# A change to a kernel

A Trainium2 kernel in raw Bass. Each change is traced through the code before it is run; then its result is given, and at the end why.

## The inputs

From the reference program:

~~~python
kernel_name = 'mk_metaformer_d2_conv_nhwc96_4aa879'
~~~

The reference program's inputs, by name, type and shape:

~~~text
x: float32 [16, 64, 64, 96]
L0_conv_W1: float32 [384, 96]
L0_conv_b1: float32 [384]
L0_conv_W2: float32 [96, 384]
L0_conv_b2: float32 [96]
L0_conv_coef: float32 [384, 3]
L0_ffn_W1: float32 [384, 96]
L0_ffn_b1: float32 [384]
L0_ffn_W2: float32 [96, 384]
L0_ffn_b2: float32 [96]
L1_conv_W_in: float32 [384, 96]
L1_conv_conv_w: float32 [192, 3]
L1_conv_conv_b: float32 [192]
L1_conv_W_x: float32 [38, 192]
L1_conv_W_dt: float32 [192, 6]
L1_conv_b_dt: float32 [192]
L1_conv_A_log: float32 [192, 16]
L1_conv_D: float32 [192]
L1_conv_W_out: float32 [96, 192]
L1_ffn_W1: float32 [384, 96]
L1_ffn_b1: float32 [384]
L1_ffn_W2: float32 [96, 384]
L1_ffn_b2: float32 [96]
~~~

## The kernel

This version passes the check below. Parts that the changes do not touch are left out, as marked.

~~~python
from contextlib import ExitStack
import concourse.bass as bass
from concourse import mybir
F32 = mybir.dt.float32
F16 = mybir.dt.float16
BF16 = mybir.dt.bfloat16
E5M2 = mybir.dt.float8e5
ACT = mybir.ActivationFunctionType
ALU = mybir.AluOpType
AX_X = mybir.AxisListType.X
SIDE = 64
C = 96
# ... lines 13 to 15 left out
BANK = 512
GRID = 100
class Chain:
    def __init__(self, eng, sem):
        self.eng, self.sem, self.base, self.n = eng, sem, 0, 0
# ... lines 21 to 39 left out
def conv_layer(nc, x, x_out, w, consts):
# ... lines 41 to 44 left out
    GROUPS = GRID // GC
# ... lines 46 to 49 left out
    ROWS = SIDE // PIECES
# ... lines 51 to 55 left out
    with ExitStack() as ctx:
        def sb(name, shape, dt=F32):
            return ctx.enter_context(nc.sbuf_tensor("conv_" + name, shape, dt))
        def sem(name):
            return ctx.enter_context(nc.semaphore("conv_" + name))
        ps = ctx.enter_context(nc.psum_tensor("conv_ps", [128, 8, BANK], F32))
# ... lines 62 to 99 left out
        normed_ready = sem("normed_ready")
# ... lines 101 to 147 left out
        def _(dve):
# ... lines 149 to 166 left out
            def rows_of(p):
                return slice(p * ROWS, (p + 1) * ROWS)
            def centre(b, p):
                rows = rows_of(p)
# ... lines 171 to 177 left out
            def variance(b, p):
                rows = rows_of(p)
                dve.wait_ge(squared, b * PIECES + p + 1)
                v.tensor_reduce(var_sums[:, rows], squares[:, rows, :], AX_X, ALU.add).then_inc(varied, 1)
            def scale(b, p):
                rows = rows_of(p)
# ... lines 184 to 241 left out
        def _(act):
            s_ = nc.scalar
            for k in (1, 2, 3, 4, 6):
                act.sem_inc(emptied[k], 1)
            def square_of(b, p):
                rows = slice(p * ROWS, (p + 1) * ROWS)
                act.wait_ge(centred, b * PIECES + p + 1)
                s_.activation(squares[:, rows, :], normed[:, rows, :], ACT.Square).then_inc(squared, 1)
            def root_of(b, p):
                rows = slice(p * ROWS, (p + 1) * ROWS)
                act.wait_ge(varied, b * PIECES + p + 1)
                s_.activation(stds[:, rows], var_sums[:, rows], ACT.Sqrt, bias=eps[:, 0:1],
                              scale=1.0 / C).then_inc(rooted, 1)
# ... lines 255 to 262 left out
            def pair(b, q, first=False):
# ... lines 264 to 311 left out
        def _(pe):
# ... lines 313 to 334 left out
            def mix(b, q, odd):
                pe.wait_ge(emptied[4], nth(b, 4, q * 2 + odd) + 2)
                pe.wait_ge(emptied[5 + odd], nth(b, 5 + odd, q) + 1)
                for i in range(GC):
                    at = ps[0:GRID, 5 + odd, i * C:(i + 1) * C]
# ... lines 340 to 344 left out
            with pe.Fori(0, images) as b:
# ... lines 346 to 364 left out
                last = GROUPS // 2 - 1
# ... lines 366 to 386 left out
def quantized_mlp(nc, name, x, x_out, w, ident_dram):
# ... lines 388 to 390 left out
    GROUPS = tokens // GROUP
    EPS = 1e-5
    U = 8
# ... lines 394 to 397 left out
    with ExitStack() as ctx:
        def sb(label, shape, dt=F32):
            return ctx.enter_context(nc.sbuf_tensor(f"{name}_{label}", shape, dt))
        def sem(label):
            return ctx.enter_context(nc.semaphore(f"{name}_{label}"))
        ps = ctx.enter_context(nc.psum_tensor(f"{name}_ps", [128, 8, BANK], F32))
# ... lines 404 to 425 left out
        ident = sb("ident", [128, 128])
        eps = sb("eps", [128, 1])
        weights_loaded = sem("weights_loaded")
        weights_ready = sem("weights_ready")
# ... lines 430 to 433 left out
        normed_ready = sem("normed_ready")
# ... lines 435 to 442 left out
        result_ready = sem("result_ready")
# ... lines 444 to 456 left out
        def _(sp):
# ... lines 458 to 477 left out
            last = GROUPS - U
# ... lines 479 to 489 left out
        def _(dve):
# ... lines 491 to 496 left out
            v.tensor_copy(w2_q[:], w2_f[:], saturate=False).then_inc(weights_ready, 1)
# ... lines 498 to 500 left out
            v.tensor_copy(b2_q[:], b2_8[:]).then_inc(weights_ready, 1)
# ... lines 502 to 512 left out
            def normalize(q, k):
                g, s = q * U + k, k % U
                dve.wait_ge(stds_ready, g + 1)
                own.done(v.reciprocal(rstds[:], stds[:, s % 2, :]))
                for i in range(PER):
                    ins = v.tensor_scalar(normed[:, s % 2, i, :], tok[:, s, i, :], moments[:, s % 2, i, 0:1],
                                          rstds[:, i:i + 1], ALU.subtract, ALU.mult)
                    own.mark(ins) if i < PER - 1 else ins.then_inc(normed_ready, 1)
# ... lines 521 to 543 left out
        def _(act):
            s_ = nc.scalar
            def root(q, k):
                g, s = q * U + k, k % U
                act.wait_ge(moments_ready, g + 1)
                s_.activation(stds[:, s % 2, :], moments[:, s % 2, :, 1], ACT.Sqrt, bias=eps[:, 0:1]).then_inc(stds_ready, 1)
            def to_h16(q, k, j):
# ... lines 551 to 554 left out
                s_.copy(h_16[:, k % 2, j, :], ps[:, H_BANK + j, :]).then_inc(h16_ready, 1)
            def quantize(q, k):
                s = k % U
                s_.activation(x_q[:, s % 2, :], ps[0:C, T_BANK + s % 2, :], ACT.Copy, saturate=False).then_inc(xq_ready, 1)
# ... lines 559 to 582 left out
        def _(pool):
            def add(q, k):
                g, s = q * U + k, k % U
                pool.wait_ge(o16_ready, g + 1 + SEED)
                pool.wait_ge(result_ready, g + 1)
                nc.gpsimd.tensor_tensor(y_16[:, s % 2, :, :], o_16[:, s % 2, :, :],
                                        b2_q[:].unsqueeze(1).to_broadcast([128, PER, C]), ALU.add).then_inc(y16_ready, 1)
                pool.wait_ge(y16_ready, g + 1 + SEED)
                nc.gpsimd.tensor_tensor(tok[:, s, :, :], tok[:, s, :, :], y_16[:, s % 2, :, :],
                                        ALU.add).then_inc(result_ready, 1)
            pool.sem_inc(result_ready, SEED)
            pool.sem_inc(y16_ready, SEED)
            pool.wait_ge(weights_ready, 3)
# ... lines 596 to 599 left out
        def _(pe):
            t = nc.tensor
            def transpose(q, k):
                s = k % U
                for i in range(PER):
                    ins = t.transpose(ps[0:C, T_BANK + s % 2, i * 128:(i + 1) * 128], normed[:, s % 2, i, :], ident[:])
                ins.then_inc(transposed, 1)
            def first(q, k):
# ... lines 608 to 619 left out
            pe.wait_ge(weights_ready, 3)
            pe.wait_ge(normed_ready, 1)
            transpose(0, 0)
            def step(q, k, g):
                at = q * U + k
                if has(g, 0):
                    pe.wait_ge(xq_ready, at + 1)
                    if g != 0:
                        pe.wait_ge(h16_ready, at * HB)
                if has(g, 2):
                    pe.wait_ge(hq_ready, at - 1 + SEED)
                if has(g, -1):
                    pe.wait_ge(normed_ready, at + 2)
                    transpose(q, k + 1)
                if has(g, 0):
                    first(q, k)
                if has(g, 2):
                    if g is not None and g >= GROUPS:
# ... lines 638 to 644 stand in the diff
    CHUNKS = TOKENS // T
    PER = T // 128
    D = 192
    JB = D // 64
    N = 16
    R = 6
    TAPS = 3
    HALO = TAPS - 1
    EPS = 1e-6
# ... lines 654 to 661 stand in the diff
    out_c = x_out.rearrange("b h w c -> (b h w) c").rearrange("(g p i) c -> g p i c", p=128, i=PER)
    with ExitStack() as ctx:
        def sb(label, shape, dt=F32):
            return ctx.enter_context(nc.sbuf_tensor(f"mamba_{label}", shape, dt))
        def sem(label):
            return ctx.enter_context(nc.semaphore(f"mamba_{label}"))
        ps = ctx.enter_context(nc.psum_tensor("mamba_ps", [128, 8, BANK], F32))
        B_BANK, DECAY_BANK, BANK_7 = 3, 4, 7
# ... lines 670 to 679 left out
        u_t = sb("u_t", [C, 2, HALO + T])
        u_tail = sb("u_tail", [C, 2, 2, HALO])
        raw = sb("raw", [128, 2, JB, T])
# ... lines 683 to 711 stand in the diff
        w_dt = sb("w_dt", [4 * N + 2 * R, JB, 128])
        b_dt = sb("b_dt", [128, JB])
# ... lines 714 to 721 left out
        weights_ready = sem("weights_ready")
# ... lines 723 to 731 left out
        normed_ready = sem("normed_ready")
# ... lines 733 to 736 left out
        raw_read = sem("raw_read")
        xc_ready = sem("xc_ready")
# ... lines 739 to 763 stand in the diff
        gated_ready = sem("gated_ready")
        projected = sem("projected")
        result_ready = sem("result_ready")
        settled = sem("settled")
        loads = []
        for b in range(2):
            on = slice(64 * b, 64 * b + 64)
            wx = w["w_x_t"].rearrange("(j k) o -> k j o", k=64)
            loads += [(w_x[on, :, 16 * b:16 * b + N], wx[:, :, R:R + N]),
# ... lines 773 to 777 left out
                      (a_log[on, :, :], w["a_log"].rearrange("(j k) n -> k j n", k=64)),
                      (conv_b[on, :], w["conv_b"].rearrange("(j k) -> k j", k=64)),
# ... lines 780 to 787 stand in the diff
            return (n % CHUNKS + CHUNKS - 1) // CHUNKS
        def over_chunks(eng, body, tail=1):
            body(0, True, False)
            with eng.Fori(1, COUNT - tail) as n:
                body(n, False, False)
            for n in range(COUNT - tail, COUNT):
# ... lines 794 to 796 left out
        def wait_past(eng, sem, value):
            if not isinstance(value, int) or value > 0:
                eng.wait_ge(sem, value)
        def settle(eng):
            eng.sem_inc(settled, 1)
        def spread_of(m, b, what):
            return spread[:, bass.ds(m % 2, 1), b, what, :, :].rearrange("p s j t -> p (s j) t")
        @block.sync
        def _(sp):
# ... lines 806 to 814 left out
            def store(n):
                sp.wait_ge(result_ready, n * 2 + 2 + SEED)
# ... lines 817 to 831 stand in the diff
                        sp.dma_start(spread[64 * q:64 * q + 64, bass.ds(m % 2, 1), b, :, j, :]
                                     .rearrange("p s a t -> p (s a) t"),
                                     raw[64 * b:64 * b + 64, :, j, :]).then_inc(spread_loaded, 16)
# ... lines 835 to 862 stand in the diff
                        sp.wait_ge(tokens_loaded, (n + SLOTS - 1) * 32)
                        load(n + SLOTS - 1)
            over_chunks(sp, body, 3)
            store(COUNT - 1)
            sp.wait_ge(stored, 32 * COUNT)
        @block.vector
        def _(dve):
# ... lines 870 to 872 left out
            v.memset(carry[:, 0, :, :], 0.0).then_inc(cleared, 1)
            v.memset(u_tail[:, 0, :, :], 0.0).then_inc(cleared, 1)
            v.memset(u_t[:, :, T:T + HALO], 0.0).then_inc(cleared, 1)
# ... lines 876 to 882 stand in the diff
                v.tensor_tensor(w_taps[:, k, :], w_in[:, 0:D], conv_w[:, k, :], ALU.mult).then_inc(weights_ready, 1)
            dve.wait_ge(a_ready, 1)
            for q in range(2):
# ... lines 886 to 892 stand in the diff
                dve.wait_ge(tokens_loaded, (m + 1) * 32)
# ... lines 894 to 901 left out
            def inflow_of(n, i):
                u = n * N + i
# ... lines 904 to 922 stand in the diff
                v.tensor_tensor(gated[:], ps[:, 0:JB, :], slot(gate, n, 2).rearrange("p s j t -> p (s j) t"),
                                ALU.mult).then_inc(gated_ready, 1)
            def to_result(n, half):
                dve.wait_ge(projected, n * 2 + half + 1)
                out = slot(tok, n, SLOTS)[:, :, :, 2 * half:2 * half + 2, :].rearrange("p s b i c -> p (s b) i c")
# ... lines 928 to 934 stand in the diff
                for i in range(N):
                    if i < N - 1:
# ... lines 937 to 950 stand in the diff
            for half in range(2):
                to_result(COUNT - 1, half)
        @block.scalar
        def _(act):
# ... lines 955 to 961 stand in the diff
                act.wait_ge(log_var_ready, m + 1)
                s_.activation(guess[:], log_var[:], ACT.Exp, scale=-0.5).then_inc(guess_ready, 1)
            def normalize(m):
                act.wait_ge(rstds_ready, m + 1)
                wait_past(act, transposed, m * 2)
                settle(act)
                tokens = slot(tok, m, SLOTS).rearrange("p s b i c -> p (s b i) c")
                for i in range(2 * PER):
                    ins = s_.activation(normed[:].rearrange("p b i c -> p (b i) c")[:, i, :], tokens[:, i, :],
                                        ACT.Identity, bias=shift[:, i:i + 1], scale=rstds[:, i:i + 1])
                ins.then_inc(normed_ready, 1)
            def to_u(m, b):
                act.wait_ge(transposed, m * 2 + b + 1)
                if b == 0:
                    s_.copy(u_tail[:, 1, :, :], u_t[:, :, T:T + HALO]).then_inc(tail_saved, 1)
                    act.wait_ge(tail_saved, m + 1)
                    s_.copy(u_t[:, :, 0:HALO], u_tail[:, bass.ds(fresh(m), 1), :, :].rearrange("c s b h -> c (s b) h"))
                s_.copy(u_t[:, b, HALO:HALO + T].rearrange("c (p i) -> c i p", i=PER),
                        ps[0:C, BANK_7, :].rearrange("c (i p) -> c i p", i=PER)).then_inc(u_ready[b], 1)
            def to_raw(m, at):
                act.wait_ge(raw_summed, m * 2 * JB + at + 1)
                k = IN_ORDER[at]
                bias = conv_b[:, k:k + 1] if k < JB else 0.0
# ... lines 985 to 990 stand in the diff
                nc.scalar.preload_act_table_set("natural_log_exp_and_others")
# ... lines 992 to 1015 stand in the diff
                    act.wait_ge(spread_loaded, (n + 1) * REPS * 16)
                for j in range(JB):
                    if j != 1:
                        wait_past(act, state_ready, (u - 1) * JB + max(2, j + 1))
                        settle(act)
# ... lines 1021 to 1024 left out
            guess_root(0)
            normalize(0)
            to_u(0, 0)
            to_u(0, 1)
            for k in range(2 * JB):
# ... lines 1030 to 1066 stand in the diff
            g_ = nc.gpsimd
            g_.memset(ones[:], 1.0).then_inc(newton_ready, 1)
            pool.wait_ge(newton_ready, 1)
            def variances(m):
                pool.wait_ge(moments_ready, m + 1)
                settle(pool)
                g_.tensor_scalar(var_eps[:], moments[:, :, 1], 1.0, EPS, ALU.mult, ALU.add).then_inc(var_ready, 1)
            def refine(m):
                pool.wait_ge(guess_ready, m + 1)
                steps = m * 5 + 1
                g_.tensor_tensor(newton[:], guess[:], guess[:], ALU.mult).then_inc(newton_ready, 1)
                pool.wait_ge(newton_ready, steps + 1)
                g_.tensor_tensor(newton[:], newton[:], var_eps[:], ALU.mult).then_inc(newton_ready, 1)
                pool.wait_ge(newton_ready, steps + 2)
                settle(pool)
                g_.tensor_scalar(newton[:], newton[:], 0.5, -1.5, ALU.mult, ALU.add).then_inc(newton_ready, 1)
                pool.wait_ge(newton_ready, steps + 3)
                g_.tensor_tensor(newton[:], newton[:], guess[:], ALU.mult).then_inc(newton_ready, 1)
                pool.wait_ge(newton_ready, steps + 4)
# ... lines 1086 to 1163 stand in the diff
                    ins = t.transpose(ps[0:C, BANK_7, i * 128:(i + 1) * 128], normed[:, b, i, :], ident[:])
                ins.then_inc(transposed, 1)
            def project_in(m, at):
                k = IN_ORDER[at]
                if at == 0:
                    pe.wait_ge(u_ready[0], m + 1)
                    pe.wait_ge(u_ready[1], m + 1)
                else:
                    pe.wait_ge(raw_read, m * 2 * JB + at)
                j = k % JB
                for b in range(2):
                    rows = slice(64 * b, 64 * b + 64)
                    if k < JB:
                        for tap in range(TAPS):
                            ins = t.matmul(ps[rows, BANK_7, :], w_taps[:, tap, j * 64:(j + 1) * 64],
                                           u_t[:, b, tap:tap + T], start=tap == 0, stop=tap == TAPS - 1)
                    else:
# ... lines 1181 to 1191 stand in the diff
                ins.then_inc(dbc_summed, 1)
            def project_v(m, j):
                if j == 0:
                    pe.wait_ge(dbc_ready, m + 1)
                else:
# ... lines 1197 to 1222 stand in the diff
                    for j in range(JB):
                        ins = t.matmul(ps[:, BANK_7, i * 2 * C:(i + 1) * 2 * C],
                                       gated[:, j, :].rearrange("d (p i) -> d i p", i=PER)[:, 2 * half + i, :],
                                       w_out[:, j, :], start=j == 0, stop=j == JB - 1)
                ins.then_inc(projected, 1)
            for b in range(2):
# ... lines 1229 to 1277 stand in the diff
            project_out(COUNT - 1, 1)
def kernel(**inputs):
    import numpy as np
# ... lines 1281 to 1284 left out
    def given(name, a):
        a = np.ascontiguousarray(a)
        arrays["in_" + name] = a
        return nc.dram_tensor("in_" + name, a.shape, mybir.dt.from_np(a.dtype), kind="ExternalInput").ap()
# ... lines 1289 to 1300 left out
    def mlp(layer):
        a = {k: np.asarray(inputs[f"L{layer}_ffn_{k}"]) for k in ("W1", "b1", "W2", "b2")}
        return {"w1_t": given(f"mlp{layer}_w1_t", a["W1"].T), "b1": given(f"mlp{layer}_b1", a["b1"]),
                "w2_t": given(f"mlp{layer}_w2_t", a["W2"].T), "b2": given(f"mlp{layer}_b2", a["b2"])}
    mlps = mlp(0), mlp(1)
    names = {"w_in_t": "W_in", "conv_w_t": "conv_w", "w_x_t": "W_x", "w_dt_t": "W_dt", "w_out_t": "W_out",
             "conv_b": "conv_b", "b_dt": "b_dt", "a_log": "A_log", "d": "D"}
    mamba = {}
# ... lines 1309 to 1325 stand in the diff
~~~

## The check

Each version is built for the chip and then run in the instruction-level simulator with its race detector on. The run must end, and the outputs must be finite and agree with the reference within bounds. A version can fail by a data race, a semaphore race, a deadlock, NaN or inf, wrong values, a read of memory that it has not written, or a refusal by the build. The simulator fills memory that was never written with NaN and refuses most reads of bytes that still belong to an earlier tile.

## Change 1, to the kernel above

~~~diff
--- before.py
+++ after.py
@@ -638,7 +638,7 @@
                         pe.wait_ge(o16_ready, g - 3 + SEED)
                     second(q, k - 2)
             over_steps(pe, step)
-def mamba_layer(nc, x, x_out, w, ident_dram, select_dram, c_rows):
+def mamba_layer(nc, x, x_out, w, ident_dram, bc_rows):
     images = x.shape[0]
     PAIRS = images // 2
     T = BANK
@@ -654,8 +654,9 @@
     COUNT = PAIRS * CHUNKS
     SLOTS = 4
     IN_ORDER = (0, 3, 1, 4, 2, 5)
-    PARTS = 4
+    STATES = 8
     C_SLOTS = 4
+    DVE_J = 2
     REPS = 4 * JB
     SEED = 2
     x_c = x.rearrange("b h w c -> (b h w) c").rearrange("(g p i) c -> g p i c", p=128, i=PER)
@@ -683,29 +684,23 @@
         xc = sb("xc", [128, JB, T])
         gate = sb("gate", [128, 2, JB, T])
         dbc = sb("dbc", [4 * N + 2 * R, T])
-        rest = sb("rest", [2 * N, T])
-        mid = sb("mid", [2 * N, T], BF16)
-        b_parts = sb("b_parts", [6 * N, 2, T], BF16)
         pos = raw[:, 0, :, :]
         e = raw[:, 1, :, :]
         logs = sb("logs", [128, JB, T])
         back = sb("back", [128, JB, T])
         spread = sb("spread", [128, 2, 2, 2, JB, T])
         inflow = sb("inflow", [128, 2, JB, T])
-        state = sb("state", [128, 2, JB, T])
-        select_f = state[0:6 * N, :, :, :].rearrange("p a j t -> p (a j t)")[:, 0:N * 128].rearrange(
-            "p (n k) -> p n k", n=N)
+        state = sb("state", [128, STATES, JB, T])
+        conv_w = state[0:C, 0, :, :].rearrange("p j t -> p (j t)")[:, 0:TAPS * D].rearrange("p (k d) -> p k d", k=TAPS)
+        b_all = sb("b_all", [128, C_SLOTS, T])
         c_all = sb("c_all", [128, C_SLOTS, T])
-        part = sb("part", [128, PARTS, JB, T])
         gated = sb("gated", [128, JB, T])
         carry = sb("carry", [128, 2, N, JB])
         ones = sb("ones", [128, JB])
         ident = sb("ident", [128, 128])
         fold = sb("fold", [128, 64])
         d_diag = sb("d_diag", [128, JB, 128])
-        select = sb("select", [6 * N, N, 128], BF16)
         w_in = sb("w_in", [C, 2 * D])
-        conv_w = sb("conv_w", [C, TAPS, D])
         w_taps = sb("w_taps", [C, TAPS, D])
         conv_b = sb("conv_b", [128, JB])
         w_x = sb("w_x", [128, JB, 4 * N + 2 * R])
@@ -739,25 +734,23 @@
         gate_ready = sem("gate_ready")
         dbc_summed = sem("dbc_summed")
         dbc_ready = sem("dbc_ready")
-        hi_ready = sem("hi_ready")
-        rest_ready = sem("rest_ready")
-        mid_ready = sem("mid_ready")
-        parts_ready = sem("parts_ready")
-        low_ready = sem("low_ready")
-        c_stored = sem("c_stored")
+        bc_stored = sem("bc_stored")
+        b_loaded = [sem(f"b{s}_loaded") for s in range(C_SLOTS)]
         c_loaded = [sem(f"c{s}_loaded") for s in range(C_SLOTS)]
         v_summed = sem("v_summed")
         v_read = sem("v_read")
         e_ready = sem("e_ready")
-        log_ready = sem("log_ready")
-        back_ready = sem("back_ready")
-        sum_ready = sem("sum_ready")
+        one_ready = sem("one_ready")
+        terms_ready = sem("terms_ready")
+        delta_summed = sem("delta_summed")
         delta_ready = sem("delta_ready")
         dx_ready = sem("dx_ready")
         spread_loaded = sem("spread_loaded")
-        b_broadcast = sem("b_broadcast")
+        b_copied = sem("b_copied")
+        skipped = sem("skipped")
         decay_ready = sem("decay_ready")
         inflow_ready = sem("inflow_ready")
+        inflow_2_ready = sem("inflow_2_ready")
         state_ready = sem("state_ready")
         part_ready = sem("part_ready")
         part_summed = sem("part_summed")
@@ -780,8 +773,8 @@
                       (b_dt[on, :], w["b_dt"].rearrange("(j k) -> k j", k=64)),
                       (d_skip[on, :], w["d"].rearrange("(j k) -> k j", k=64)),
                       (fold[on, :], ident_dram[0:64, 0:64])]
-        loads += [(w_in[:], w["w_in_t"]), (ident[:], ident_dram), (select_f, select_dram),
-                  (conv_w[:], w["conv_w_t"].partition_broadcast(C))]
+        loads += [(w_in[:], w["w_in_t"]), (ident[:], ident_dram),
+                  (conv_w, w["conv_w_t"].partition_broadcast(C))]
         LOADED = 16 * len(loads)
         block = ctx.enter_context(nc.Block())
         def fresh(n):
@@ -817,15 +810,20 @@
                 for b in range(2):
                     sp.dma_start(out_c[address(n, b)].rearrange("g p i c -> p g i c"),
                                  slot(tok, n, SLOTS)[:, :, b, :, :]).then_inc(stored, 16)
-            def store_c(m):
+            def store_bc(m):
                 sp.wait_ge(dbc_ready, m + 1)
-                sp.dma_start(c_rows[bass.ds(m % 2, 1)].rearrange("s r t -> (s r) t"), dbc[2 * N:4 * N, :]
-                             ).then_inc(c_stored, 16)
+                sp.dma_start(bc_rows[bass.ds(m % 2, 1)].rearrange("s r t -> (s r) t"), dbc[0:4 * N, :]
+                             ).then_inc(bc_stored, 16)
+            def rows_of(m, i, first):
+                at = first + (i % 2) * N + i // 2 * 2
+                rows = bc_rows[bass.ds(m % 2, 1), at:at + 2, :]
+                return rows.rearrange("s q t -> (s q) t").unsqueeze(1).to_broadcast([2, 64, T])
+            def load_b(m, i):
+                sp.dma_start(b_all[:, i % C_SLOTS, :], rows_of(m, i, 0)).then_inc(b_loaded[i % C_SLOTS], 16)
             def load_c(m, i):
-                rows = c_rows[bass.ds(m % 2, 1), (i % 2) * N + i // 2 * 2:(i % 2) * N + i // 2 * 2 + 2, :]
-                rows = rows.rearrange("s q t -> (s q) t").unsqueeze(1).to_broadcast([2, 64, T])
-                sp.dma_start(c_all[:, i % C_SLOTS, :], rows).then_inc(c_loaded[i % C_SLOTS], 16)
+                sp.dma_start(c_all[:, i % C_SLOTS, :], rows_of(m, i, 2 * N)).then_inc(c_loaded[i % C_SLOTS], 16)
             def spread_out(m, j):
+                sp.wait_ge(delta_ready, m * JB + j + 1)
                 sp.wait_ge(dx_ready, m * JB + j + 1)
                 for b in range(2):
                     for q in range(2):
@@ -835,28 +833,36 @@
             for n in range(SLOTS):
                 load(n)
                 sp.wait_ge(tokens_loaded, (n + 1) * 32)
-            store_c(0)
-            sp.wait_ge(c_stored, 16)
+            store_bc(0)
+            sp.wait_ge(bc_stored, 16)
             for i in range(C_SLOTS):
+                load_b(0, i)
                 load_c(0, i)
             for j in range(JB):
                 spread_out(0, j)
+            sp.wait_ge(b_copied, 1)
+            sp.wait_ge(inflow_2_ready, 1)
+            load_b(0, C_SLOTS)
             def body(n, first, last):
                 for i in range(N):
+                    if i == 7 and not last:
+                        store_bc(n + 1)
+                    if i == N - C_SLOTS - 1 and not last:
+                        sp.wait_ge(bc_stored, (n + 2) * 16)
+                        settle(sp)
                     if i < N - C_SLOTS or not last:
-                        if i == N - C_SLOTS:
-                            sp.wait_ge(c_stored, (n + 2) * 16)
-                            settle(sp)
                         sp.wait_ge(part_ready, n * N + i + 1)
                         if i < N - C_SLOTS:
                             load_c(n, i + C_SLOTS)
                         else:
                             load_c(n + 1, i + C_SLOTS - N)
-                    if i == 8 and not last:
-                        store_c(n + 1)
-                    if i in (10, 11, 12) and not last:
-                        spread_out(n + 1, i - 10)
-                    if i == 13 and not first:
+                    if i < N - C_SLOTS - 1:
+                        load_b(n, i + C_SLOTS + 1)
+                    elif not last:
+                        load_b(n + 1, i + C_SLOTS + 1 - N)
+                    if i in (11, 12, 13) and not last:
+                        spread_out(n + 1, i - 11)
+                    if i == 14 and not first:
                         store(n - 1)
                     if i == 15 and not first and not (isinstance(n, int) and n + SLOTS - 1 >= COUNT):
                         sp.wait_ge(stored, n * 32)
@@ -876,7 +882,6 @@
             v.memset(w_out[:], 0.0).then_inc(cleared, 1)
             dve.sem_inc(result_ready, SEED)
             dve.wait_ge(weights_loaded, LOADED)
-            v.tensor_copy(select[:], select_f).then_inc(weights_ready, 1)
             for j in range(JB):
                 v.tensor_scalar(d_diag[:, j, :], ident[:], d_skip[:, j:j + 1], None, ALU.mult).then_inc(weights_ready, 1)
             for k in range(TAPS):
@@ -886,7 +891,7 @@
                 on = slice(64 * q, 64 * q + 64)
                 v.tensor_scalar(a_neg[on, :, :], a_exp[on, :, :].rearrange("p j (h q) -> p q j h", q=2)[:, q],
                                 -1.0, None, ALU.mult).then_inc(weights_ready, 1)
-            dve.wait_ge(weights_ready, 1)
+            dve.wait_ge(weights_ready, 2 + JB + TAPS)
             def tokens_of(m):
                 return slot(tok, m, SLOTS).rearrange("p s b i c -> p (s b i) c")
             def statistics(m):
@@ -904,19 +909,25 @@
                 if i == 0:
                     dve.wait_ge(spread_loaded, (n + 1) * REPS * 16)
                 wait_past(dve, state_ready, (u - 1) * JB)
-                dve.wait_ge(b_broadcast, u + 1)
-                v.tensor_tensor(inflow[:, i % 2, :, :], spread_of(n, i % 2, 1),
-                                ps[:, B_BANK, :].unsqueeze(1).to_broadcast([128, JB, T]),
+                dve.wait_ge(b_copied, u + 1)
+                v.tensor_tensor(inflow[:, i % 2, 0:DVE_J, :], spread_of(n, i % 2, 1)[:, 0:DVE_J, :],
+                                ps[:, B_BANK, :].unsqueeze(1).to_broadcast([128, DVE_J, T]),
                                 ALU.mult).then_inc(inflow_ready, 1)
             def scan(n, i):
                 u = n * N + i
-                wait_past(dve, part_ready, u - 1)
+                wait_past(dve, part_summed, (u - STATES) // 2 + 1 if isinstance(u, int)
+                          else n * (N // 2) + (i - STATES) // 2 + 1)
                 dve.wait_ge(decay_ready, u + 1)
                 dve.wait_ge(inflow_ready, u + 1)
                 for j in range(JB):
+                    if j == DVE_J:
+                        dve.wait_ge(inflow_2_ready, u + 1)
                     start = carry[:, bass.ds(fresh(n), 1), i, j:j + 1].rearrange("p a b -> p (a b)")
-                    v.tensor_tensor_scan(state[:, i % 2, j, :], ps[:, DECAY_BANK + j, :], inflow[:, i % 2, j, :],
+                    v.tensor_tensor_scan(state[:, i % STATES, j, :], ps[:, DECAY_BANK + j, :], inflow[:, i % 2, j, :],
                                          start, ALU.mult, ALU.add).then_inc(state_ready, 1)
+            def to_dx(m, j):
+                dve.wait_ge(delta_summed, m * JB + j + 1)
+                v.tensor_tensor(raw[:, 1, j, :], ps[:, BANK_7, :], xc[:, j, :], ALU.mult).then_inc(dx_ready, 1)
             def to_gated(n):
                 dve.wait_ge(gate_ready, n + 1)
                 dve.wait_ge(part_summed, (n + 1) * (N // 2))
@@ -928,7 +939,8 @@
                 v.tensor_tensor(out, out, ps[:, BANK_7, 0:4 * C].rearrange("p (i b c) -> p b i c", i=2, b=2),
                                 ALU.add).then_inc(result_ready, 1)
             statistics(0)
-            dve.wait_ge(normed_ready, 1)
+            for j in range(JB):
+                to_dx(0, j)
             statistics(1)
             inflow_of(0, 0)
             def body(n, first, last):
@@ -937,14 +949,19 @@
                         inflow_of(n, i + 1)
                     elif not last:
                         inflow_of(n + 1, 0)
-                    if i == 2 and not first:
+                    if i == 3 and not first:
                         to_gated(n - 1)
                     scan(n, i)
-                    if i == 3 and not (isinstance(n, int) and n + 2 >= COUNT):
+                    if i == 8 and not (isinstance(n, int) and n + 2 >= COUNT):
                         statistics(n + 2)
-                    if i == 7 and not first:
+                    if i == 11 and not last:
+                        to_dx(n + 1, 0)
+                    if i == 12 and not last:
+                        to_dx(n + 1, 1)
+                        to_dx(n + 1, 2)
+                    if i == 13 and not first:
                         to_result(n - 1, 0)
-                    if i == 12 and not first:
+                    if i == 14 and not first:
                         to_result(n - 1, 1)
             over_chunks(dve, body, 2)
             to_gated(COUNT - 1)
@@ -955,7 +972,7 @@
             s_ = nc.scalar
             act.wait_ge(weights_loaded, LOADED)
             s_.activation(a_exp[:], a_log[:], ACT.Exp).then_inc(a_ready, 1)
-            act.wait_ge(weights_ready, 3 + JB + TAPS)
+            act.wait_ge(weights_ready, 2 + JB + TAPS)
             def guess_root(m):
                 act.wait_ge(var_ready, m + 1)
                 s_.activation(log_var[:], var_eps[:], ACT.Ln).then_inc(log_var_ready, 1)
@@ -985,6 +1002,7 @@
                 s_.activation(raw[:, k // JB, k % JB, :], ps[:, BANK_7, :], ACT.Identity, bias=bias).then_inc(raw_read, 1)
             def silus(m):
                 act.wait_ge(raw_read, (m + 1) * 2 * JB)
+                wait_past(act, skipped, m)
                 s_.activation(xc[:], raw[:, 0, :, :], ACT.Silu).then_inc(xc_ready, 1)
                 s_.activation(slot(gate, m, 2).rearrange("p s j t -> p (s j) t"), raw[:, 1, :, :], ACT.Silu
                               ).then_inc(gate_ready, 1)
@@ -992,24 +1010,30 @@
             def to_dbc(m):
                 act.wait_ge(dbc_summed, m + 1)
                 s_.copy(dbc[:], ps[0:4 * N + 2 * R, BANK_7, :]).then_inc(dbc_ready, 1)
-                act.wait_ge(dbc_ready, m + 1)
-                s_.copy(b_parts[0:2 * N, bass.ds(m % 2, 1), :].rearrange("p s t -> p (s t)"), dbc[0:2 * N, :]
-                        ).then_inc(hi_ready, 1)
-            def to_mid(m):
-                act.wait_ge(rest_ready, m + 1)
-                s_.copy(mid[:], rest[:]).then_inc(mid_ready, 1)
-                s_.copy(b_parts[2 * N:4 * N, bass.ds(m % 2, 1), :].rearrange("p s t -> p (s t)"), rest[:]
-                        ).then_inc(parts_ready, 1)
-            def softplus(m, j):
+            def to_v(m, j):
                 if j == 0:
                     act.wait_ge(gate_ready, m + 1)
                 act.wait_ge(v_summed, m * JB + j + 1)
                 s_.activation(pos[:, j, :], ps[:, BANK_7, :], ACT.Relu, bias=b_dt[:, j:j + 1])
                 s_.activation(logs[:, j, :], ps[:, BANK_7, :], ACT.Abs, bias=b_dt[:, j:j + 1]).then_inc(v_read, 1)
-                act.wait_ge(v_read, m * JB + j + 1)
-                s_.activation(e[:, j, :], logs[:, j, :], ACT.Exp, scale=-1.0).then_inc(e_ready, 1)
-                act.wait_ge(e_ready, m * JB + j + 1)
-                s_.activation(logs[:, j, :], e[:, j, :], ACT.Ln, bias=1.0).then_inc(log_ready, 1)
+            def to_e(m):
+                act.wait_ge(v_read, (m + 1) * JB)
+                s_.activation(e, logs[:], ACT.Exp, scale=-1.0).then_inc(e_ready, 1)
+            def to_log(m):
+                act.wait_ge(e_ready, m + 1)
+                s_.activation(logs[:], e, ACT.Ln, bias=1.0)
+                s_.activation(back[:], e, ACT.Identity, bias=1.0).then_inc(one_ready, 1)
+            def to_back(m):
+                act.wait_ge(one_ready, m + 1)
+                s_.activation(back[:], back[:], ACT.Identity, bias=1.0, scale=-1.0).then_inc(terms_ready, 1)
+            def to_delta(m, j):
+                act.wait_ge(delta_summed, m * JB + j + 1)
+                s_.copy(pos[:, j, :], ps[:, BANK_7, :]).then_inc(delta_ready, 1)
+            def copy_b(n, i):
+                u = n * N + i
+                act.wait_ge(b_loaded[i % C_SLOTS], (n * (N // C_SLOTS) + i // C_SLOTS + 1) * 16)
+                wait_past(act, inflow_ready, u)
+                s_.copy(ps[:, B_BANK, :], b_all[:, i % C_SLOTS, :]).then_inc(b_copied, 1)
             def decay_of(n, i):
                 u = n * N + i
                 if i == 0:
@@ -1030,37 +1054,59 @@
                 to_raw(0, k)
             silus(0)
             to_dbc(0)
-            to_mid(0)
             for j in range(JB):
-                softplus(0, j)
+                to_v(0, j)
+            to_e(0)
+            to_log(0)
+            to_back(0)
+            for j in range(JB):
+                to_delta(0, j)
             guess_root(1)
             normalize(1)
+            copy_b(0, 0)
             decay_of(0, 0)
+            copy_b(0, 1)
             def body(n, first, last):
                 more = not (isinstance(n, int) and n + 2 >= COUNT)
                 for i in range(N):
+                    if i < N - 2:
+                        copy_b(n, i + 2)
+                    elif not last:
+                        copy_b(n + 1, i + 2 - N)
+                    if not last:
+                        if i == 0:
+                            to_u(n + 1, 0)
+                            to_u(n + 1, 1)
+                        if i in (1, 2, 3):
+                            to_raw(n + 1, 2 * i - 2)
+                            to_raw(n + 1, 2 * i - 1)
+                        if i == 5:
+                            silus(n + 1)
+                        if i == 6:
+                            to_dbc(n + 1)
+                        if i == 7:
+                            to_v(n + 1, 0)
+                            to_v(n + 1, 1)
+                        if i == 8:
+                            to_v(n + 1, 2)
+                            to_e(n + 1)
+                        if i == 9:
+                            to_log(n + 1)
+                        if i == 10:
+                            to_back(n + 1)
+                        if i == 11:
+                            to_delta(n + 1, 0)
+                            to_delta(n + 1, 1)
+                        if i == 12:
+                            to_delta(n + 1, 2)
+                    if i == 13 and more:
+                        guess_root(n + 2)
+                    if i == 14 and more:
+                        normalize(n + 2)
                     if i < N - 1:
                         decay_of(n, i + 1)
                     elif not last:
                         decay_of(n + 1, 0)
-                    if not last:
-                        if i == 0:
-                            to_u(n + 1, 0)
-                            to_u(n + 1, 1)
-                        if 1 <= i < 1 + 2 * JB:
-                            to_raw(n + 1, i - 1)
-                        if i == 6:
-                            silus(n + 1)
-                        if i == 8:
-                            to_dbc(n + 1)
-                        if i in (9, 10, 11):
-                            softplus(n + 1, i - 9)
-                        if i == 9:
-                            to_mid(n + 1)
-                    if i == 5 and more:
-                        guess_root(n + 2)
-                    if i == 7 and more:
-                        normalize(n + 2)
             over_chunks(act, body, 2)
         @block.gpsimd
         def _(pool):
@@ -1086,78 +1132,50 @@
                 settle(pool)
                 g_.tensor_scalar(rstds[:], newton[:], -1.0, 0.0, ALU.mult, ALU.add).then_inc(newton_ready, 1)
                 g_.tensor_tensor(shift[:], moments[:, :, 0], newton[:], ALU.mult).then_inc(rstds_ready, 1)
-            def to_rest(m):
-                pool.wait_ge(hi_ready, m + 1)
-                g_.tensor_tensor(rest[:], dbc[0:2 * N, :],
-                                 b_parts[0:2 * N, bass.ds(m % 2, 1), :].rearrange("p s t -> p (s t)"),
-                                 ALU.subtract).then_inc(rest_ready, 1)
-            def to_low(m):
-                pool.wait_ge(mid_ready, m + 1)
-                g_.tensor_tensor(b_parts[4 * N:6 * N, bass.ds(m % 2, 1), :].rearrange("p s t -> p (s t)"),
-                                 rest[:], mid[:], ALU.subtract).then_inc(low_ready, 1)
-                pool.wait_ge(low_ready, m + 1)
-            def to_delta(m, j):
-                k = m * JB + j
-                pool.wait_ge(e_ready, k + 1)
-                settle(pool)
-                g_.tensor_scalar(back[:, j, :], e[:, j, :], 1.0, 1.0, ALU.mult, ALU.add).then_inc(back_ready, 1)
-                pool.wait_ge(log_ready, k + 1)
-                g_.tensor_tensor(pos[:, j, :], pos[:, j, :], logs[:, j, :], ALU.add).then_inc(sum_ready, 1)
-                pool.wait_ge(back_ready, 3 * k + 1)
-                settle(pool)
-                g_.tensor_scalar(back[:, j, :], back[:, j, :], 1.0, -1.0, ALU.mult, ALU.add).then_inc(back_ready, 1)
-                pool.wait_ge(back_ready, 3 * k + 2)
-                g_.tensor_tensor(back[:, j, :], e[:, j, :], back[:, j, :], ALU.subtract).then_inc(back_ready, 1)
-                pool.wait_ge(back_ready, 3 * k + 3)
-                pool.wait_ge(sum_ready, k + 1)
-                g_.tensor_tensor(pos[:, j, :], pos[:, j, :], back[:, j, :], ALU.add).then_inc(delta_ready, 1)
-                pool.wait_ge(delta_ready, k + 1)
-                if j == 0:
-                    pool.wait_ge(xc_ready, m + 1)
-                g_.tensor_tensor(e[:, j, :], pos[:, j, :], xc[:, j, :], ALU.mult).then_inc(dx_ready, 1)
+            def inflow_of(n, i):
+                u = n * N + i
+                if i == 0:
+                    pool.wait_ge(spread_loaded, (n + 1) * REPS * 16)
+                pool.wait_ge(b_loaded[i % C_SLOTS], (n * (N // C_SLOTS) + i // C_SLOTS + 1) * 16)
+                g_.tensor_tensor(inflow[:, i % 2, DVE_J:JB, :].rearrange("p j t -> p (j t)"),
+                                 spread_of(n, i % 2, 1)[:, DVE_J, :], b_all[:, i % C_SLOTS, :],
+                                 ALU.mult).then_inc(inflow_2_ready, 1)
             variances(0)
             refine(0)
             variances(1)
-            to_rest(0)
-            to_low(0)
-            for j in range(JB):
-                to_delta(0, j)
             refine(1)
+            inflow_of(0, 0)
+            inflow_of(0, 1)
             def body(n, first, last):
                 more = not (isinstance(n, int) and n + 2 >= COUNT)
                 for i in range(N):
                     u = n * N + i
                     pool.wait_ge(state_ready, (u + 1) * JB)
-                    g_.tensor_tensor(carry[:, 1, i, :], state[:, i % 2, :, T - 1], ones[:], ALU.mult)
-                    wait_past(pool, part_summed, n * (N // 2) + i // 2 - 1)
+                    g_.tensor_tensor(carry[:, 1, i, :], state[:, i % STATES, :, T - 1], ones[:], ALU.mult)
                     pool.wait_ge(c_loaded[i % C_SLOTS], (n * (N // C_SLOTS) + i // C_SLOTS + 1) * 16)
-                    g_.tensor_tensor(part[:, i % PARTS, :, :], state[:, i % 2, :, :],
+                    g_.tensor_tensor(state[:, i % STATES, :, :], state[:, i % STATES, :, :],
                                      c_all[:, i % C_SLOTS, :].unsqueeze(1).to_broadcast([128, JB, T]),
                                      ALU.mult).then_inc(part_ready, 1)
-                    if i == 4 and more:
+                    if i < N - 2:
+                        inflow_of(n, i + 2)
+                    elif not last:
+                        inflow_of(n + 1, i + 2 - N)
+                    if i == 9 and more:
                         variances(n + 2)
-                    if i == 6 and more:
+                    if i == 13 and more:
                         refine(n + 2)
-                    if not last:
-                        if i == 8:
-                            to_rest(n + 1)
-                        if i == 9:
-                            pool.wait_ge(part_ready, u + 1)
-                            to_low(n + 1)
-                        if i in (9, 10, 11):
-                            to_delta(n + 1, i - 9)
             over_chunks(pool, body, 2)
         @block.tensor
         def _(pe):
             t = nc.tensor
-            pe.wait_ge(weights_ready, 3 + JB + TAPS)
+            pe.wait_ge(weights_ready, 2 + JB + TAPS)
             def transpose(m, b):
                 if b == 0:
                     pe.wait_ge(normed_ready, m + 1)
                     if not (isinstance(m, int) and m <= 1):
                         pe.wait_ge(result_ready, m * 2 - 2)
-                    if not (isinstance(m, int) and m == 0):
-                        pe.wait_ge(v_read, m * JB)
+                    wait_past(pe, delta_ready, m * JB)
+                    wait_past(pe, dx_ready, m * JB)
                 else:
                     pe.wait_ge(u_ready[0], m + 1)
                 for i in range(PER):
@@ -1181,11 +1199,9 @@
                         ins = t.matmul(ps[rows, BANK_7, :], w_in[:, D + j * 64:D + (j + 1) * 64],
                                        u_t[:, b, HALO:HALO + T], start=True, stop=True)
                 ins.then_inc(raw_summed, 1)
-            def project_dbc(m, after_result):
+            def project_dbc(m):
                 pe.wait_ge(xc_ready, m + 1)
                 pe.wait_ge(raw_read, (m + 1) * 2 * JB)
-                if after_result:
-                    pe.wait_ge(result_ready, m * 2 - 1)
                 for j in range(JB):
                     ins = t.matmul(ps[0:4 * N + 2 * R, BANK_7, :], w_x[:, j, :], xc[:, j, :],
                                    start=j == 0, stop=j == JB - 1)
@@ -1197,26 +1213,28 @@
                     pe.wait_ge(v_read, m * JB + j)
                 t.matmul(ps[:, BANK_7, :], w_dt[4 * N:4 * N + 2 * R, j, :], dbc[4 * N:4 * N + 2 * R, :],
                          start=True, stop=True).then_inc(v_summed, 1)
-            def spread_b(n, i):
-                u = n * N + i
-                if i == 0:
-                    pe.wait_ge(parts_ready, n + 1)
-                    pe.wait_ge(low_ready, n + 1)
-                wait_past(pe, inflow_ready, u)
-                t.matmul(ps[:, B_BANK, :], select[:, i, :],
-                         b_parts[:, bass.ds(n % 2, 1), :].rearrange("p s t -> p (s t)"),
-                         start=True, stop=True).then_inc(b_broadcast, 1)
-            def accumulate(n, pair, first):
-                if pair == 0 and not first:
-                    pe.wait_ge(gated_ready, n)
+            def sum_delta(m, j):
+                if j == 0:
+                    pe.wait_ge(terms_ready, m + 1)
+                    pe.wait_ge(v_read, (m + 1) * JB)
+                else:
+                    pe.wait_ge(delta_ready, m * JB + j)
+                    pe.wait_ge(dx_ready, m * JB + j)
+                for at, term in enumerate((pos, logs, e, back)):
+                    ins = t.matmul(ps[:, BANK_7, :], ident[:], term[:, j, :], start=at == 0, stop=at == 3)
+                ins.then_inc(delta_summed, 1)
+            def skip(n):
+                wait_past(pe, gated_ready, n)
+                for j in range(JB):
+                    ins = t.matmul(ps[:, j, :], d_diag[:, j, :], xc[:, j, :], start=True, stop=False)
+                ins.then_inc(skipped, 1)
+            def accumulate(n, pair):
                 pe.wait_ge(part_ready, n * N + pair * 2 + 2)
                 for j in range(JB):
                     for b in range(2):
-                        ins = t.matmul(ps[64 * b:64 * b + 64, j, :], fold[:], part[:, (pair * 2 + b) % PARTS, j, :],
-                                       start=pair == 0, stop=pair == N // 2 - 1)
+                        ins = t.matmul(ps[64 * b:64 * b + 64, j, :], fold[:], state[:, (pair * 2 + b) % STATES, j, :],
+                                       start=False, stop=pair == N // 2 - 1)
                 ins.then_inc(part_summed, 1)
-            def skip(n, j):
-                t.matmul(ps[:, j, :], d_diag[:, j, :], xc[:, j, :], start=False, stop=False)
             def project_out(n, half):
                 pe.wait_ge(gated_ready, n + 1)
                 for i in range(2):
@@ -1229,49 +1247,51 @@
                 transpose(0, b)
             for k in range(2 * JB):
                 project_in(0, k)
-            project_dbc(0, False)
+            project_dbc(0)
             for j in range(JB):
                 project_v(0, j)
-            spread_b(0, 0)
+            for j in range(JB):
+                sum_delta(0, j)
             def body(n, first, last):
                 for i in range(N):
-                    if i < N - 1:
-                        spread_b(n, i + 1)
-                    elif not last:
-                        spread_b(n + 1, 0)
+                    if i == 4:
+                        skip(n)
                     if i % 2 == 0 and i >= 4:
-                        accumulate(n, i // 2 - 2, first)
+                        accumulate(n, i // 2 - 2)
                     elif i % 2 == 0 and not first:
-                        accumulate(n - 1, N // 2 - 2 + i // 2, False)
-                    if i == 4:
-                        skip(n, 0)
-                        skip(n, 1)
-                    if i == 6:
-                        skip(n, 2)
-                    if i == 0 and not last:
-                        transpose(n + 1, 0)
-                        transpose(n + 1, 1)
-                    if 1 <= i < 1 + 2 * JB and not last:
-                        project_in(n + 1, i - 1)
-                    if i == 7 and not first:
+                        accumulate(n - 1, N // 2 - 2 + i // 2)
+                    if not last:
+                        if i == 0:
+                            transpose(n + 1, 0)
+                            transpose(n + 1, 1)
+                        if i in (1, 2, 3):
+                            project_in(n + 1, 2 * i - 2)
+                            project_in(n + 1, 2 * i - 1)
+                        if i == 6:
+                            project_dbc(n + 1)
+                        if i == 7:
+                            project_v(n + 1, 0)
+                            project_v(n + 1, 1)
+                        if i == 8:
+                            project_v(n + 1, 2)
+                        if i == 11:
+                            sum_delta(n + 1, 0)
+                        if i == 12:
+                            sum_delta(n + 1, 1)
+                            sum_delta(n + 1, 2)
+                    if i == 13 and not first:
                         if last:
                             pe.wait_ge(result_ready, n * 2)
                         else:
-                            pe.wait_ge(raw_read, (n + 2) * 2 * JB)
+                            pe.wait_ge(delta_ready, (n + 2) * JB)
+                            pe.wait_ge(dx_ready, (n + 2) * JB)
                         project_out(n - 1, 0)
-                    if i == 8 and not last:
-                        project_dbc(n + 1, not first)
-                    if i in (9, 10, 11) and not last:
-                        project_v(n + 1, i - 9)
-                    if i == 12 and not first:
-                        if last:
-                            pe.wait_ge(result_ready, n * 2 + 1)
-                        else:
-                            pe.wait_ge(v_read, (n + 2) * JB)
+                    if i == 14 and not first:
+                        pe.wait_ge(result_ready, n * 2 + 1)
                         project_out(n - 1, 1)
             over_chunks(pe, body)
-            accumulate(COUNT - 1, N // 2 - 2, False)
-            accumulate(COUNT - 1, N // 2 - 1, False)
+            accumulate(COUNT - 1, N // 2 - 2)
+            accumulate(COUNT - 1, N // 2 - 1)
             pe.wait_ge(result_ready, COUNT * 2)
             project_out(COUNT - 1, 0)
             pe.wait_ge(result_ready, COUNT * 2 + 1)
@@ -1309,17 +1329,12 @@
     for key, name in names.items():
         a = np.asarray(inputs["L1_conv_" + name])
         mamba[key] = given("mamba_" + key, a.T if key.endswith("_t") and key != "b_dt" else a)
-    select = np.zeros((3, 2, 16, 8, 2, 2, 64), np.float32)
-    for b in range(2):
-        for n in range(16):
-            select[:, b, n, n // 2, b, n % 2, :] = 1.0
-    select = given("select", select.reshape(96, 16, 128))
     ident = given("ident", np.eye(128, dtype=np.float32))
     mid = [nc.dram_tensor(f"x{i}", tuple(x.shape), F32, kind="Internal").ap() for i in (1, 2, 3)]
-    c_rows = nc.dram_tensor("c_rows", (2, 32, BANK), F32, kind="Internal").ap()
+    bc_rows = nc.dram_tensor("bc_rows", (2, 64, BANK), F32, kind="Internal").ap()
     out = nc.dram_tensor("out", tuple(x.shape), F32, kind="ExternalOutput").ap()
     conv_layer(nc, x, mid[0], conv, consts)
     quantized_mlp(nc, "mlp0", mid[0], mid[1], mlps[0], ident)
-    mamba_layer(nc, mid[1], mid[2], mamba, ident, select, c_rows)
+    mamba_layer(nc, mid[1], mid[2], mamba, ident, bc_rows)
     quantized_mlp(nc, "mlp1", mid[2], out, mlps[1], ident)
     return run_bass_kernel_spmd(nc, [arrays], core_ids=[0]).results[0]["out"]
~~~

### Trace

1. The diff, hunk by hunk.
 - Signature and constants: `PARTS` goes; `STATES = 8` and `DVE_J = 2` come.
 - Buffers: `rest`, `mid`, `b_parts`, `part` and `select` go. `state` grows to 8 slots, `b_all` is new, and `conv_w` aliases `state` slot 0.
 - Semaphores: ten go and eleven come, counting four `b_loaded`.
 - SP: stores B and C rows to `bc_rows`, adds `load_b`, moves the spreads to i=11..13.
 - DVE: makes two of three inflow columns, adds `to_dx`, scans into `i % STATES`.
 - ACT: softplus terms in bulk, `to_delta`, `copy_b`, a new schedule.
 - Pool: the third inflow column, and C multiplied in place.
 - PE: `sum_delta`, an opening `skip`, accumulation from `state`.
 - Host: `select` goes; `bc_rows` is (2, 64, 512).

2. Space in bytes. Gone: rest 2048, mid 1024, b_parts 2048, part 24576, select 4096, conv_w 2304, together 36096. New: state +36864, b_all 8192, together 45056. Growth is 8960. The visible buffers, from u_t to b_dt, add to 191332. `tok` (inferred [128,4,2,4,96]) 12288, `normed` 3072, `w_out` 2304 and the a_ arrays about 480 bring it to about 209476. The Trainium skill's SBUF page gives about 208 KiB, 212992. The hidden remainder seems to be small statistics, so it likely fits, though the total cannot be fully formed.

3. Weights. `conv_w` needs 3·192 = 576 floats of slot 0's 1536, and is loaded before `weights_loaded`. Increments on `weights_ready` are JB + TAPS + 2 = 8, matching all three waits. Could the first scan overwrite `conv_w` early? DVE waits for 8 before that, so no.

4. B rows. Trip i takes row `(i % 2) * N + i // 2 * 2` and the next, each spread over 64 partitions. The old `select` placed batch i%2, states 2(i//2)+q in half q; the rows agree. `bc_rows` is written from `dbc[0:4 * N]`, B at 0 and C at 2N, and `sp.wait_ge(bc_stored, ...)` precedes the first load of the new chunk at i=11. In body n, i=7 stores n+1 into the other slot.

5. Does `load_b(n, i + 5)` overwrite slot (i+1)%4 too early? SP has waited for part i. Pool issued `inflow_of(n, i+1)` before part i. Part i needs scan i, and DVE ran `inflow_of(n, i+1)` first, with `dve.wait_ge(b_copied, u + 1)` at u = i+1. Both readers are finished. At i=11 the load is (n+1,0) over slot 0's state 12, by the same argument; at i=15 it is (n+1,4) over (n+1,0). The startup load has its two explicit waits.

6. B_BANK: `copy_b` at index i+2 waits `inflow_ready` for i+2 completed, so the DVE reader of i+1 is finished. First trips: copy 0, inflow 0, copy 1, inflow 1, copy 2. No cycle. Pool's `inflow_of` touches only `b_all`, `spread` and `inflow`, all in SBUF, which respects its lack of a PSUM port.

7. Inflow column 2: `inflow_of(n, i + 2)` on Pool rewrites slot i%2 after `state_ready` (u+1)·3, so scan i has read it. The scan waits `inflow_2_ready` u+1 at j=2.

8. State slots. Scan u needs pair (u-8)//2 folded. For u=8 the wait is 1; for n≥1, i=0 it is 8n-3, i.e. pair 4 of the previous chunk; i=15 gives 8n+4. For u<8 it is non-positive and skipped. The in-place multiply follows the carry read on Pool, each core on its own partitions. A later scan's read of `carry` is covered because the awaited `part_summed` rests on a later `part_ready`.

9. PE accumulation. `skip(n)` at i=4 comes after pair 7 of n-1 (i=2) and waits `gated_ready` n. Its start=True covers all 128 partitions of banks 0..2, and pairs then add with start=False. `has_written` is therefore set everywhere. `silus(n+1)` at i=5 waits `skipped` n+1 before overwriting `xc`.

10. Softplus: old delta = pos + log(1+e) + (e - ((1+e)-1)). New `back` is 1 - (1+e), and the identity matmuls sum pos, logs, e and back: the same value. `e` is `raw[:, 1]`; Silu of the gate finishes before `to_e` through `gate_ready`. `to_delta` rewrites `pos` j and `to_dx` rewrites `e` j only after `delta_summed`. The Pool multiply `e = pos * xc` becomes DVE's PSUM times `xc`, one PSUM input, which is legal.

11. Can the new exchanges deadlock, at a middle trip?
 - ACT i=11 waits for `sum_delta(n+1,1)` at PE i=12, before `decay_of(n,12)`.
 - PE needs part n·16+10 and `dx_ready` for column 0, which follows scan 11 on DVE. Scan 11 needs decay 11 (ACT i=10), inflow 11 and only 8n+2 sums. It proceeds.
 - DVE i=12 then needs decay 12 and `copy_b(n,13)`, the latter issued before ACT's block.
 - SP at i=13 needs dx column 2 from DVE i=12; the loads needed until then are already issued.
 - Pool i=13 refine meets ACT i=13 guess; ACT i=14 normalize follows. PE i=13 and 14 pair with `to_result`. SP i=14 waits for a result that needs nothing later from SP.

12. Bank 7 handovers. `transpose` waits `delta_ready`, `dx_ready` and result 2m-2. With the seed, that is chunk m-3's second half, the last `project_out` before it. `sum_delta` waits both readers of the previous column. In the last body `project_out` waits result 2n, then 2n+1. No write overtakes a reader.

13. One exposure stays in bank 7. After `delta_summed`, ACT's `s_.copy(pos[:, j, :], ps[:, BANK_7, :])` and DVE's `to_dx` read the same bank and quadrants, with nothing between them. The Trainium skill's PSUM page says even read against read on one bank × quadrant raises a collision on silicon. No bytes are in conflict, since neither writes the bank. Whether the check counts read against read is not settled by the printed lines.

14. Statistics: `statistics(n+2)` at i=8 follows scan 8, which waits for pair 0 of chunk n and hence for Pool past `refine(n+1)`, the last reader of `moments`. In the prologue the `to_dx(0, j)` waits imply the first normalization. The spread slot for n+1 was last read in n-1, and SP has passed chunk n parts.

15. Weighing: ordering, counts, arithmetic and schedule close. The riskiest new access is the pair of bank 7 reads, closed against later writes by `pe.wait_ge(delta_ready, ...)` and `pe.wait_ge(dx_ready, ...)`, but open as a simultaneous read. Space is the lesser risk. The forecast is a pass, with a bank conflict as the main alternative.

Verdict before the run: it passes the check (chance of passing: 66 in 100).

### Result

The version failed with a data race.

~~~text
PsumBankConflict: PSUM bank conflict (core 0): Activation READ(mamba_ps) and the earlier DVE READ(mamba_ps) both use PSUM bank 7, partitions 0-31, and nothing orders them: the earlier instruction is DVE instruction #3414 and engine Activation is only synchronized with DVE instructions through #3413.
Prior Instruction I-4572 : DVE TensorTensor wait:S[mamba_delta_summed]>=1 out=[dt.float32@mamba_raw_set+1536:[[3072, 128], [1, 512]]] in=[dt.float32@mamba_ps_set+3584:[[4096, 128], [1, 512]], dt.float32@mamba_xc_set:[[1536, 128], [1, 512]]] op=AluOpType.mult  update:S[mamba_dx_ready]++1
Current Instruction I-5892 : ACT TensorCopy wait:S[mamba_delta_summed]>=1 out=[dt.float32@mamba_raw_set:[[3072, 128], [1, 512]]] in=[dt.float32@mamba_ps_set+3584:[[4096, 128], [1, 512]]]  update:S[mamba_delta_ready]++1
~~~

## Trying a fix

Step 13 found it: `s_.copy(pos[:, j, :], ps[:, BANK_7, :])` (I-5892) and `to_dx` (I-4572, DVE #3414) wait only for `delta_summed` >= 1. DVE must wait for `delta_ready`: the reverse wait would stall ACT's column 1 at i=11, before `decay_of(n, 12)`, which scan 12 needs.

~~~diff
--- before.py
+++ after.py
@@ -928,4 +928,5 @@
             def to_dx(m, j):
                 dve.wait_ge(delta_summed, m * JB + j + 1)
+                dve.wait_ge(delta_ready, m * JB + j + 1)
                 v.tensor_tensor(raw[:, 1, j, :], ps[:, BANK_7, :], xc[:, j, :], ALU.mult).then_inc(dx_ready, 1)
             def to_gated(n):
~~~

Each DVE read of bank 7 now follows ACT's copy of the same column, and PE already waits for both before its next write. The new risk is a cycle. ACT needs only inflow 12 before columns 0 and 1 and inflow 13 before column 2; DVE issues each before the matching `to_dx`. The next `delta_ready` increment follows `dx_ready`, so counts hold and space is unchanged. A hidden later fault remains the main doubt. Chance of passing: 83 in 100.

The patched version failed with a data race.

~~~text
RaceCondition: Single-core race (core 0)
WRITE(mamba_state) without proper synchronization with prior op READ(mamba_state) which is Pool instruction #615, but this WRITE is only synchronized with Pool instructions through #613.
Prior Instruction I-7119 :  PL TensorTensor wait:S[mamba_state_ready]>=3 out=[dt.float32@mamba_carry_set+48:[[96, 128], [1, 3]]] in=[dt.float32@mamba_state_set+511:[[12288, 128], [512, 3]], dt.float32@mamba_ones_set:[[3, 128], [1, 3]]] op=AluOpType.mult 
Current Instruction I-7121 :  PL TensorTensor wait:S[mamba_c0_loaded]>=16 out=[dt.float32@mamba_state_set:[[12288, 128], [1, 1536]]] in=[dt.float32@mamba_state_set:[[12288, 128], [1, 1536]], dt.float32@mamba_c_all_set:[[2048, 128], [0, 3], [1, 512]]] op=AluOpType.mult  update:S[mamba_part_ready]++1
~~~

### A second try, on top of the first

The first fault is gone; a second that it hid now shows. Pool #615 (I-7119) reads `state[:, i % STATES, :, T - 1]` into `carry` and increments nothing. I-7121 then overwrites slot 0 in place. Its waits cover `state_ready` >= 3 and `mamba_c0_loaded` >= 16, neither of which follows the carry read, so Pool is known only through #613. Step 8 let program order carry this. The old multiply wrote `part`, leaving `state` unharmed; the change's in-place destination set the fault off. The repair must supply completion of the carry read before the multiply. No existing semaphore marks it: `part_ready` comes after the multiply. A separate count does, reaching `u + 1` at trip u. The other new same-engine reuses, such as `back` and `logs`, already have waits between uses.

~~~diff
--- before.py
+++ after.py
@@ -749,4 +749,5 @@
         b_copied = sem("b_copied")
         skipped = sem("skipped")
+        carry_read = sem("carry_read")
         decay_ready = sem("decay_ready")
         inflow_ready = sem("inflow_ready")
@@ -1153,5 +1154,6 @@
                     u = n * N + i
                     pool.wait_ge(state_ready, (u + 1) * JB)
-                    g_.tensor_tensor(carry[:, 1, i, :], state[:, i % STATES, :, T - 1], ones[:], ALU.mult)
+                    g_.tensor_tensor(carry[:, 1, i, :], state[:, i % STATES, :, T - 1], ones[:], ALU.mult).then_inc(carry_read, 1)
+                    pool.wait_ge(carry_read, u + 1)
                     pool.wait_ge(c_loaded[i % C_SLOTS], (n * (N // C_SLOTS) + i // C_SLOTS + 1) * 16)
                     g_.tensor_tensor(state[:, i % STATES, :, :], state[:, i % STATES, :, :],
~~~

Each in-place multiply now follows its own carry read. The semaphore has one producer and one waiter, both Pool: one increment per trip from zero, u + 1 after trip u, so neither a cycle nor a count race arises. It takes one more semaphore, while the change removed ten and added eleven, and no SBUF. Wrong order among later-trip accesses, not reached by this run, remains the main risk. Chance of passing: 82 in 100.

The patched version passed the check.

The first wait was run alone in the first try: the bank conflict was gone and the race over `state` remained. The second wait was run only on top of the first, and the patched version was not run on a chip. The patch cures the bank conflict and gives up the overlap of the two bank 7 reads. DVE's kept `delta_summed` wait is redundant, since `delta_ready` follows it. The first forecast's "ACT needs only inflow 12" is false: columns 1 and 2 each also need `dx_ready` for the column before, through `sum_delta`.

## Why change 1 failed

Two rules decide the case. The first is in the Trainium skill's PSUM page: two engines may not access one PSUM bank in one 32-partition quadrant unless something orders them, reads included. Before the change ACT alone read bank 7 in this phase; Pool formed delta and its product with `xc` in SBUF.

The second is the check's, as the second run shows: between two compute instructions of one engine too, a write over bytes that the earlier one reads needs a wait or an explicit drain that covers that read's completion. Before the change the C multiply wrote `part`, and the next scan into the same `state` slot waited for a later `part_ready`.

A chip would be harmed if the bank 7 reads overlap: the page measured ScalarE read against VectorE read on one bank and quadrant raising `PSUM_COLLISION` (status 1004), with readers mostly getting wrong data. For the carry read no such harm is shown, since each Q7 core finishes its own share before it starts the next instruction; there the second wait only meets the check's rule. This kernel on a chip: not run.

The trace in hindsight. Step 13 found the exact pair, and step 15 named it as the main alternative, but both left it undecided. Step 13 gave the page's rule rightly and held open only whether the check counts read against read; the first run shows that it does. Step 15's "ordering, counts, arithmetic and schedule close" is false for the ordering: the carry read was not covered as the check requires. Step 12's remark that `sum_delta` waits for both readers is true, but it protects only against a later write, not the readers from each other.

Step 8's reasoning on the in-place multiply holds for the cores: both Pool instructions cover the same partitions from start 0, so each core reads its own share for `carry` before overwriting it. It did not ask whether any wait or explicit drain covers that read, which the check requires, and the second run failed there. The first fault had hidden this one; the patched version waits for the carry read and passes. The figures in step 2, 36096 bytes removed and 45056 added, stand.

To carry over. When a change gives one PSUM bank a second reader on another engine, check that one read is ordered after the other's completion, by a direct wait or through another engine; two waits on the same producer's semaphore leave the reads unordered, and read against read on one bank and quadrant is a conflict. When it turns a write in place, check also that a wait or an explicit drain covers each earlier read of those bytes, on the same engine too.
